# A change to a kernel

A Trainium2 kernel in raw Bass. Each change is traced through the code before it is run; then its result is given, and at the end why.

## The inputs

From the reference program:

~~~python
kernel_name = 'mk_flamingo_gated_d1_seqx_r4_c4e83a'
~~~

The reference program's inputs, by name, type and shape:

~~~text
x: float32 [8, 512, 256]
ctx_1024: float32 [8, 512, 256]
g_xattn: float32 [1]
g_ffn: float32 [1]
L0_xattn_Wq: float32 [256, 256]
L0_xattn_Wk: float32 [256, 256]
L0_xattn_Wv: float32 [256, 256]
L0_xattn_Wo: float32 [256, 256]
L0_ffn_Wg: float32 [256, 8]
L0_ffn_bg: float32 [8]
L0_ffn_W1: float32 [8, 256, 256]
L0_ffn_b1: float32 [8, 256]
L0_ffn_W2: float32 [8, 256, 256]
L0_ffn_b2: float32 [8, 256]
~~~

## The kernel

This version passes the check below. Parts that the changes do not touch are left out, as marked.

~~~python
from contextlib import ExitStack
import concourse.bass as bass
from concourse import mybir
ALU = mybir.AluOpType
ACT = mybir.ActivationFunctionType
AX = mybir.AxisListType
F32 = mybir.dt.float32
BF16 = mybir.dt.bfloat16
I32 = mybir.dt.int32
U32 = mybir.dt.uint32
P = 128
D = 256
KC = D // P
H = 16
EPS = 1e-5
T8 = 8
E = 8
DE = D + E
RING = 8
OUT = 4
EARLY = 2 * RING
SPREAD = 16 * T8
WARM = 7
LATE = 16 * (E // 2) * 3
W1 = KC * D + KC
W1_RING = 4
MEAN, RSTD, TOK = D + E, D + E + 1, D + E + 2
ROW = D + E + 4
C_ID, C_TRI, C_REV, C_BASE, C_TRI8 = 0, P, 2 * P, 2 * P + 8, 2 * P + 16
C_TOK = C_TRI8 + 64
C_NUM = C_TOK + 32
C_BLK = C_NUM + E * 32
C_END = C_BLK + 2
def wait(eng, sem, value):
    if isinstance(value, int) and value <= 0:
        return
    eng.wait_ge(sem, value)
def wait_apart(eng, sem, value, passed):
    if isinstance(value, int) and value <= 0:
        return
    eng.wait_ge(sem, value)
    eng.sem_inc(passed, 1)
class Steps:
    def __init__(self, eng, sem, call, per_call):
        self.eng, self.sem, self.base, self.per, self.at = eng, sem, call * per_call, per_call, 0
    def then(self, ins, passed=None):
        ins.then_inc(self.sem, 1)
        self.at += 1
        assert self.at <= self.per
        if passed is None:
            self.eng.wait_ge(self.sem, self.base + self.at)
        else:
            wait_apart(self.eng, self.sem, self.base + self.at, passed)
def flamingo_block(nc, x, x_t, ctx_t, g_x, g_f, w_kv, w_qg, w_o, wo_t, bg, w1b, w2, b2, consts, out):
    tokens = x.shape[0]
    tiles = tokens // P
    pairs = tiles // 2
    region = P + tokens
    blocks = tiles + E - 1
    last_pair = pairs - 1
    last_batch = pairs // 2 - 1
    early_tiles = 2 * (last_pair - 3)
    assert EARLY * P <= early_tiles * P - E * (P - 1)
    x_v = x.rearrange("(p j) d -> p j d", p=P)
    rows = nc.dram_tensor("routed_rows", (E * region, ROW), F32).ap()
    with ExitStack() as stack:
        def sb(name, shape, dt=F32):
            return stack.enter_context(nc.sbuf_tensor("sb_" + name, shape, dt))
        def ps(name, shape):
            return stack.enter_context(nc.psum_tensor("ps_" + name, shape, F32))
        def sem(name):
            return stack.enter_context(nc.semaphore(name))
        cst = sb("cst", [P, C_END])
        wkv = sb("wkv", [P, 2, KC, D])
# ... lines 75 to 80 left out
        wo_sb = w2_sb[:, 0]
        b2_sb = sb("b2", [P, E, D])
        gates = sb("gates", [P, 2])
        tg = sb("tg", [P, 2])
        gelu_0 = sb("gelu_0", [P, 2])
        tri = sb("tri", [P, P], BF16)
# ... lines 87 to 138 left out
        lap_d = sb("lap_d", [P, 32], BF16)
        skip = sb("skip", [P, 64])
        tab_f = sb("tab_f", [P, 2, 32])
        tab_t = sb("tab_t", [P, 2, 32])
        tab = sb("tab", [P, 2, 64], I32)
        w1_all = sb("w1_all", [P, E, W1])
        w1_sb = [kb[0][:].rearrange("p t f -> p (t f)")[:, W1 * i:W1 * (i + 1)] for i in range(W1_RING)]
        spare = wkv[:].rearrange("p v k c -> p (v k c)")
        xb = [sb(f"xb_{i}", [P, ROW])[:] for i in range(RING - 3)] + [spare[:, ROW * i:ROW * (i + 1)] for i in range(3)]
        xbn = [ct[0][:, i].rearrange("p s t -> p (s t)") for i in range(2)]
        xbt = [ct[1][:, i] for i in range(2)]
        ht = [sb(f"ht_{i}", [P, KC, P]) for i in range(2)]
        yo = [sb(f"yo_{i}", [P, D]) for i in range(2)]
        yf = [y_k[0][:, D * i:D * (i + 1)] for i in range(2)] + [q_n[:, i, :] for i in range(2)]
        tok_i = [sb(f"tok_i_{i}", [P, 1], U32) for i in range(OUT)]
        so = ps("so", [P, 512])
        av = ps("av", [P, 512])
# ... lines 156 to 159 left out
        x_t_ps = [pr[:, 512 * i:512 * i + D] for i in range(2)]
        h_ps = [so[:, 0:D], tr[:, 0:D]]
        y_ps = [av[:, 0:D], to[:, 0:D]]
        lap_ps = qo[:, 960:992]
        def rows_of(j):
            return xs[j // 2][:, 2 * (j % 2):2 * (j % 2) + 2, :]
        def row_numbers(m):
            first = 4 if isinstance(m, int) and m == last_batch else 0
            return pos_i[:, first:first + 4]
        def rank_ps(m, first, end):
            bank = qo[:, 448:512] if isinstance(m, int) and m == last_batch else av
            return bank[:, first:end]
        cst_in, gate_in, late_in = sem("cst_in"), sem("gate_in"), sem("late_in")
        wkv_in, wq_in, wo_in = [sem(f"wkv_in{v}") for v in range(2)], sem("wq_in"), sem("wo_in")
        x_in = [sem(f"x_in{i}") for i in range(2)]
        xt_in = [sem(f"xt_in{i}") for i in range(2)]
        ct_in = [sem(f"ct_in{i}") for i in range(2)]
        kb_in = [sem(f"kb_in{i}") for i in range(2)]
        vb_in = [sem(f"vb_in{i}") for i in range(2)]
        kb_clear = [sem(f"kb_clear{i}") for i in range(2)]
        vb_clear = [sem(f"vb_clear{i}") for i in range(2)]
        const_step, consts_ok, zero_ok = sem("const_step"), sem("consts_ok"), sem("zero_ok")
        tanh_ok, mean_done, wqg_ok = sem("tanh_ok"), sem("mean_done"), sem("wqg_ok")
        wog_done, wog_ok = sem("wog_done"), sem("wog_ok")
        passed_dve, passed_pool = sem("passed_dve"), sem("passed_pool")
        ln_step, ln_var, ln_pow, qn_done = sem("ln_step"), sem("ln_var"), sem("ln_pow"), sem("qn_done")
        q_done, kv_done, k0_done = sem("q_done"), sem("kv_done"), sem("k0_done")
        yq_out, yk_out, yv_out = sem("yq_out"), sem("yk_out"), sem("yv_out")
        score_done = sem("score_done")
        max_done, sub_done, exp_done = sem("max_done"), sem("sub_done"), sem("exp_done")
        at_done, at_out = sem("at_done"), sem("at_out")
        sum_done, inv_done, rt_done = sem("sum_done"), sem("inv_done"), sem("rt_done")
        av_done = sem("av_done")
        om_done = sem("om_done")
        cn_done, ot_done, ot_out, wo_done = sem("cn_done"), sem("ot_done"), sem("ot_out"), sem("wo_done")
        res_step, res_var, res_pow = sem("res_step"), sem("res_var"), sem("res_pow")
        pick_step, oh_done, rank_done = sem("pick_step"), sem("oh_done"), sem("rank_done")
        pos_step, rank_read, pos_done = sem("pos_step"), sem("rank_read"), sem("pos_done")
        routed = sem("routed")
        pad_in = sem("pad_in")
        tab_step, tab_done, turned = sem("tab_step"), sem("tab_done"), sem("turned")
        left_done, taken_step, lap_step = sem("left_done"), sem("taken_step"), sem("lap_step")
        lap_done, lap_spread = sem("lap_done"), sem("lap_spread")
        xb_in = [sem(f"xb_in{i}") for i in range(RING)]
        w1_done = sem("w1_done")
        xbn_done, xbt_done, xbt_out = sem("xbn_done"), sem("xbt_done"), sem("xbt_out")
        h_done, gelu_done = sem("h_done"), sem("gelu_done")
        y_done, yb_done, yf_done = sem("y_done"), sem("yb_done"), sem("yf_done")
        stored = [sem(f"stored{i}") for i in range(OUT)]
        ident = cst[:, C_ID:C_ID + P]
        block = stack.enter_context(nc.Block())
        def slots(eng, pre, slot, end=None, first=2, last=2, step=2):
            pre()
            for k in range(first):
                slot(k, k % step, k // 2)
            with eng.Fori(0, (pairs - first - last) // step) as turn:
                for k in range(first, first + step):
                    slot(step * turn + k, k % step, step // 2 * turn + k // 2)
            for k in range(pairs - last, pairs - 2 if end else pairs):
                slot(k, k % step, k // 2)
            if end:
                end()
        def has(k, shift):
            return not isinstance(k, int) or 0 <= k + shift < pairs
        def block_slots(eng, slot, skew, first=EARLY):
            with eng.Fori(first // RING, blocks // RING) as turn:
                for q in range(RING):
                    slot(RING * turn + q, q, turn)
            for b in range(blocks - blocks % RING, blocks + skew):
                slot(b, b % RING, b // RING)
        def divide(eng, n):
            eng.wait_ge(om_done, n + 1)
            eng.wait_ge(rt_done, n + 1)
            wait(eng, ot_done, n)
            eng.tensor_tensor(cn[:].rearrange("p u h i -> p h u i"), om[:].rearrange("p h (u i) -> p h u i", u=2),
                              rt[:].rearrange("p (u i) -> p u i", u=2).unsqueeze(1).broadcast_to([P, H, 2, H]),
                              ALU.mult).then_inc(cn_done, 1)
        def landed(sems, q, t, ahead, count):
            return sems[(q + ahead) % 2], count * (t + (q + ahead) // 2 + 1)
        def load_x(eng, n, i, count):
            wait(eng, x_in[i], count)
            eng.dma_start(x_sb[:, bass.ds(2 * n, 2), 0:D], x_v[:, bass.ds(2 * n, 2), :]).then_inc(x_in[i], 16)
        def load_ct(eng, n, i):
            wait(eng, kv_done, n - 1 if not isinstance(n, int) or n > 1 else 0)
            eng.dma_start(ct[i][:].rearrange("p a b c -> p (a b c)"),
                          ctx_t[bass.ds(n, 1)].rearrange("a p f -> p (a f)")).then_inc(ct_in[i], 16)
        def load_xt(eng, n, i):
            wait(eng, q_done, n - 1 if not isinstance(n, int) or n > 1 else 0)
            eng.dma_start(xt[i][:].rearrange("p a b c -> p (a b c)"),
                          x_t[bass.ds(n, 1)].rearrange("a p f -> p (a f)")).then_inc(xt_in[i], 16)
        def spread_k(eng, n, i, blocks_of):
            eng.wait_ge(yk_out, n + 1)
            for t in blocks_of:
                eng.dma_start(kb[i][H * t:H * t + H, t, :], y_k[i][H * t:H * t + H, :]).then_inc(kb_in[i], 16)
        def spread_v(eng, n, i, blocks_of):
            wait(eng, av_done, n - 1 if not isinstance(n, int) or n > 1 else 0)
            eng.wait_ge(yv_out, n + 1)
            for t in blocks_of:
                c, s = t // 2, t % 2
                eng.dma_start(vb[i][H * t:H * t + H, 4 * s + c, :], y_v[i][H * t:H * t + H, :]).then_inc(vb_in[i], 16)
        @block.sync
        def _(sp):
            def late_w2(e):
                sp.dma_start(w2_sb[:, bass.ds(e, 2)], w2[:, bass.ds(e, 2)]).then_inc(late_in, 16)
            def late_w1(e):
                sp.dma_start(w1_all[:, bass.ds(e, 2), :], w1b.rearrange("e p f -> p e f")[:, bass.ds(e, 2)]).then_inc(late_in, 16)
            def late_b2(e):
                sp.dma_start(b2_sb[:, bass.ds(e, 2), :].rearrange("p e d -> p (e d)"),
                             b2.rearrange("(e d) -> e d", d=D)[bass.ds(e, 2)].rearrange("e d -> (e d)").partition_broadcast(P)).then_inc(late_in, 16)
                sp.dma_start(rows.rearrange("(e r) w -> r e w", e=E)[0:P, bass.ds(e, 2)],
                             pad_row[:].unsqueeze(1).broadcast_to([P, 2, ROW])).then_inc(pad_in, 16)
            load_ct(sp, 0, 0)
# ... lines 272 to 284 left out
            def slot(k, q):
                spread_k(sp, k + 2, q, range(T8))
                spread_v(sp, k + 2, q, range(T8))
# ... lines 288 to 296 left out
            for k in range(E + 2, pairs - 2):
                late_w1(2 * (k - E - 2))
                spread_k(sp, k + 2, k % 2, range(T8))
                spread_v(sp, k + 2, k % 2, range(0, T8, 2) if k + 2 == last_pair else range(T8))
            def fetch(b, q, turn):
                row = sp.value_load(tab[0:1, 0, bass.ds(b, 1)], min_val=0, max_val=(E - 1) * region + tokens)
                wait(sp, yf_done, b - RING + 1)
                sp.dma_start(xb[q], rows[bass.ds(row, P), :]).then_inc(xb_in[q], 16)
            sp.wait_ge(tab_done, 1)
            sp.wait_ge(routed, 32 * (last_pair - 3))
            for b in range(EARLY):
                fetch(b, b % RING, b // RING)
            sp.wait_ge(tab_done, 2)
            sp.wait_ge(routed, 32 * pairs)
            sp.wait_ge(pad_in, 16 * E // 2)
            block_slots(sp, fetch, 0)
            for i in range(OUT):
                sp.wait_ge(stored[i], 16 * ((blocks + OUT - 1 - i) // OUT))
        @block.tensor
        def _(pe):
            def project_kv(n, i, s):
                for kc in range(KC):
                    last = pe.matmul(pr[:, s * 512:(s + 1) * 512], lhsT=ct[i][:, kc, s, :], rhs=wkv[:, :, kc, :],
                                     start=(kc == 0), stop=(kc == KC - 1))
                if s == 1:
                    last.then_inc(kv_done, 1)
            def project_first(v, s):
                for kc in range(KC):
                    last = pe.matmul(pr[:, 512 * v + D * s:512 * v + D * s + D], lhsT=ct[0][:, kc, s, :],
                                     rhs=wkv[:, v, kc, :], start=(kc == 0), stop=(kc == KC - 1))
                if s == 1:
                    last.then_inc((k0_done, kv_done)[v], 1)
            def project_264(src, w, dst, done, halves=(0, 1)):
                for s in halves:
                    for kc in range(KC):
                        last = pe.matmul(dst[:, s * 512:s * 512 + DE], lhsT=src[:, kc, s, :], rhs=w[:, kc, :],
                                         start=(kc == 0), stop=(kc == KC - 1))
                if 1 in halves:
                    last.then_inc(done, 1)
            def project_q(n, i):
                wait(pe, qn_done, n)
                wait(pe, res_step, 3 * (n - 3) + 1 if not isinstance(n, int) or n > 2 else 0)
                project_264(xt[i], wqg_c, qo, q_done)
            def project_q_last():
                pe.wait_ge(xt_in[1], 16 * (pairs // 2))
                pe.wait_ge(yk_out, pairs)
                pe.wait_ge(yv_out, pairs)
                project_264(xt[1], wqg_c, pr, q_done)
            def scores(n, i):
                pe.wait_ge(yq_out, n + 1)
                wait(pe, sub_done, n)
                for r in range(4):
                    for u in range(2):
                        for q in range(4):
                            b = 16 * u + 4 * q + r
                            last = pe.matmul(so[32 * q:32 * q + 32, r * P:(r + 1) * P],
                                             lhsT=y_q[:, 4 * q + r, u:u + 2, :].rearrange("p a b -> p (a b)"),
                                             rhs=kb[i][:, :, H * b:H * b + H], start=(u == 0), stop=(u == 1))
                last.then_inc(score_done, 1)
            def transpose_a(n):
                pe.wait_ge(exp_done, n + 1)
                wait(pe, at_out, n)
                for r in range(4):
                    last = pe.transpose(tr[:, r * P:(r + 1) * P], pe_x[:, r * P:(r + 1) * P], ident)
                last.then_inc(at_done, 1)
            def values(n, i, batch):
                pe.wait_ge(at_out, n + 1)
                wait(pe, om_done, n)
                if batch is not None:
                    pe.wait_ge(rank_read, 2 * batch + 2)
                for r in range(4):
# ... lines 368 to 374 left out
            def transpose_o(n):
                pe.wait_ge(cn_done, n + 1)
                wait(pe, ot_out, n)
                if isinstance(n, int) and n == 0:
                    pe.wait_ge(wog_ok, 1)
                for kc in range(KC):
                    for u in range(2):
                        q = (kc * 2 + u) * P
                        last = pe.transpose(to[:, q:q + P],
                                            cn[:, u, 8 * kc:8 * kc + 8, :].rearrange("p h i -> p (h i)"), ident)
                last.then_inc(ot_done, 1)
            def project_o(n):
                pe.wait_ge(ot_out, n + 1)
                pe.wait_ge(qn_done, n + 3)
                if isinstance(n, int) and n == 0:
                    pe.wait_ge(wog_ok, 1)
                project_264(ot, wog, qo, wo_done)
            def project_o_13(s):
                if s == 0:
                    pe.wait_ge(ot_out, last_pair - 1)
                    pe.wait_ge(res_step, 3 * (last_pair - 3) + 1)
                project_264(ot, wog, qo, wo_done, (s,))
            def project_o_14(s):
                if s == 0:
                    pe.wait_ge(ot_out, last_pair)
                    pe.wait_ge(qn_done, pairs)
                project_264(ot_14, wog, pr, wo_done, (s,))
            def project_o_15(s):
                if s == 0:
                    pe.wait_ge(ot_out, pairs)
                    pe.wait_ge(res_step, 3 * (last_pair - 2) + 1)
                project_264(ot, wog, qo, wo_done, (s,))
            def ranks(m):
                pe.wait_ge(oh_done, m + 1)
                if not isinstance(m, int) or m < last_batch:
                    pe.wait_ge(om_done, 2 * m + 3 if not isinstance(m, int) or m < last_batch - 1 else pairs)
                pe.matmul(rank_ps(m, 0, 5 * E), lhsT=tri[:], rhs=oh_b[:].rearrange("p s e -> p (s e)"), start=True, stop=False)
                for s in range(4):
                    last = pe.matmul(rank_ps(m, (s + 1) * E, 5 * E), lhsT=ones[:],
                                     rhs=oh_b[:, s].unsqueeze(1).broadcast_to([P, 4 - s, E]), start=False, stop=(s == 3))
                last.then_inc(rank_done, 1)
            def slot(k, q, t):
                pe.wait_ge(*landed(kb_in, q, t, 0, SPREAD))
                scores(k, q)
                if has(k, 2):
                    pe.wait_ge(*landed(ct_in, q, t, 2, 16))
                    pe.wait_ge(yk_out, k + 2)
                    pe.wait_ge(yv_out, k + 2)
                    project_kv(k + 2, q, 0)
                if has(k, -1):
                    transpose_o(k - 1)
                if has(k, 1):
                    pe.wait_ge(*landed(xt_in, q, t, 1, 16))
                    project_q(k + 1, 1 - q)
                transpose_a(k)
                batch = t - 1 if q == 1 and has(k, -3) else None
                if batch is not None:
                    ranks(batch)
                if has(k, 2):
                    project_kv(k + 2, q, 1)
                if has(k, -1):
                    project_o(k - 1)
                if isinstance(k, int) and k == 0:
                    wo_gates()
                pe.wait_ge(*landed(vb_in, q, t, 0, SPREAD))
                values(k, q, batch)
            def wo_gates():
                pe.wait_ge(wo_in, 32)
                for hc in range(KC):
                    for kc in range(KC):
                        last = pe.matmul(to[:, hc * E:(hc + 1) * E], lhsT=wo_sb[:, kc, hc * P:(hc + 1) * P],
                                         rhs=wqg_c[:, kc, D:DE], start=(kc == 0), stop=(kc == KC - 1))
                last.then_inc(wog_done, 1)
            def warm():
                pe.wait_ge(const_step, 1)
                for _ in range(WARM):
                    pe.matmul(av[:, 0:P], lhsT=mean_w[:], rhs=mean_w[:], start=True, stop=True)
            def pre():
# ... lines 453 to 481 left out
                project_o_13(0)
                pe.wait_ge(vb_in[0], SPREAD * (pairs // 2))
                values(n, 0, None)
                pe.wait_ge(kb_in[1], SPREAD * (pairs // 2))
                scores(n + 1, 1)
                transpose_o(n)
                project_o_13(1)
                project_o_14(0)
                transpose_a(n + 1)
                project_o_14(1)
                pe.wait_ge(vb_in[1], SPREAD * (pairs // 2))
                values(n + 1, 1, None)
                pe.wait_ge(late_in, LATE)
                pe.wait_ge(tab_done, 1)
                transpose_b(0, 0)
                transpose_b(1, 1)
                layer1(0, 0, 0)
                transpose_o(n + 1)
                layer1(1, 1, 0)
                transpose_b(2, 0)
                project_o_15(0)
                ranks(last_batch - 1)
                project_o_15(1)
                layer2(0, 0)
                transpose_b(3, 1)
            def transpose_b(b, i):
                pe.wait_ge(xbn_done, b + 1)
                wait(pe, xbt_out, b - 1)
                if isinstance(b, int) and b == 0:
                    pe.wait_ge(res_step, 3 * (last_pair - 1) + 1)
                for kc in range(KC):
                    last = pe.transpose(x_t_ps[i][:, kc * P:(kc + 1) * P], xbn[i][:, kc * P:(kc + 1) * P], ident)
                last.then_inc(xbt_done, 1)
            def layer1(b, q, turn):
                i = q % 2
                pe.wait_ge(xbt_out, b + 1)
                pe.wait_ge(w1_done, b + 1)
                wait(pe, gelu_done, b - 1)
                for ic in range(KC):
                    for kc in range(KC):
                        last = pe.matmul(h_ps[i][:, ic * P:(ic + 1) * P],
                                         lhsT=w1_sb[q % W1_RING][:, kc * D + ic * P:kc * D + (ic + 1) * P],
                                         rhs=xbt[i][:, kc, :], start=(kc == 0), stop=(kc == KC - 1))
                last.then_inc(h_done, 1)
            def layer2(b, i):
                ex = pe.value_load(tab[0:1, 1, bass.ds(b, 1)], min_val=0, max_val=E - 1)
                pe.wait_ge(gelu_done, b + 1)
                wait(pe, yb_done, b - 1)
                if isinstance(b, int) and b == 0:
                    pe.wait_ge(rank_read, 2 * last_batch)
                if isinstance(b, int) and b == 1:
                    pe.wait_ge(ot_out, pairs)
                for ic in range(KC):
                    last = pe.matmul(y_ps[i], lhsT=ht[i][:, ic, :],
                                     rhs=w2_sb[:, bass.ds(ex, 1), ic, :].rearrange("p a d -> p (a d)"),
                                     start=(ic == 0), stop=(ic == KC - 1))
                last.then_inc(y_done, 1)
            def expert_slot(b, q, turn):
                i = q % 2
                known = isinstance(b, int)
                if not known or b < blocks:
                    layer1(b, q, turn)
                if not known or b > 0:
                    layer2(b - 1, 1 - i)
                if not known or b + 2 < blocks:
                    transpose_b(b + 2, i)
            slots(pe, pre, slot, end)
            for b in range(2, EARLY):
                if b == 4:
                    layer1(4, 4, 0)
                    layer2(3, 1)
                    pe.wait_ge(res_step, 3 * last_pair + 1)
                    ranks(last_batch)
                    transpose_b(6, 0)
                else:
                    expert_slot(b, b % RING, b // RING)
                if b == RING + 4:
                    pe.wait_ge(lap_done, 1)
                    pe.matmul(lap_ps, lhsT=ones[:], rhs=lap_d[:], start=True, stop=True).then_inc(lap_spread, 1)
            block_slots(pe, expert_slot, 1)
        @block.scalar
        def _(act):
            def scale_q(n, src=qo):
                act.wait_ge(q_done, n + 1)
                act.wait_ge(ln_pow, n + 1)
                wait(act, yq_out, n)
                act.copy(x_sb[:, bass.ds(2 * n, 2), D:DE], src[:].rearrange("p (s c) -> p s c", s=2)[:, :, D:DE])
                for s in range(2):
                    last = act.activation(q_n[:, s, :], src[:, 512 * s:512 * s + D], ACT.Copy, scale=rstd[:, s:s + 1])
                last.then_inc(qn_done, 1)
            def exps(n):
                act.wait_ge(sub_done, n + 1)
                act.activation(pe_x[:], pe_x[:], ACT.Exp, scale=float(H) ** -0.5).then_inc(exp_done, 1)
            def copy_at(n):
                act.wait_ge(at_done, n + 1)
                wait(act, av_done, n)
                act.copy(at[:, :, 0:3:2, :], tr[:].rearrange("p (a u i) -> p a u i", a=16, u=2)).then_inc(at_out, 1)
            def copy_ot(n, dst=ot):
                act.wait_ge(ot_done, n + 1)
                if dst is ot:
                    wait(act, wo_done, n if not isinstance(n, int) or n < last_pair else n - 1)
                act.copy(dst[:].rearrange("p k s (c t) -> p k (s c) t", c=4),
                         to[:].rearrange("p (k t b) -> p k b t", k=KC, b=T8)).then_inc(ot_out, 1)
            def slot(k, q, t):
                if has(k, 3):
                    load_ct(act, k + 3, 1 - q)
                if has(k, 2):
                    load_x(act, k + 2, q, 16 * (t + 1))
                    load_xt(act, k + 2, q)
                exps(k)
                if has(k, -1):
                    copy_ot(k - 1)
                if has(k, 1):
                    scale_q(k + 1)
                copy_at(k)
            def pre():
# ... lines 598 to 615 left out
                act.wait_ge(gate_in, 48)
                act.activation(tg[:], gates[:], ACT.Tanh).then_inc(tanh_ok, 1)
            def expert_slot(b, q, turn):
                i = q % 2
                known = isinstance(b, int)
                if not known or b < blocks:
                    gelu(b, q)
                if not known or b + 2 < blocks:
                    copy_xbt(b + 2, i)
                if not known and q == RING - W1_RING + 1:
                    act.wait_ge(tab_done, 2)
                if not known or b + 3 < blocks:
                    copy_w1(b + 3, q + 3)
            def copy_w1(b, q):
                ex = act.value_load(tab[0:1, 1, bass.ds(b, 1)], min_val=0, max_val=E - 1)
                wait(act, gelu_done, b - W1_RING + 1)
                act.copy(w1_sb[q % W1_RING], w1_all[:, bass.ds(ex, 1), :].rearrange("p a f -> p (a f)")).then_inc(w1_done, 1)
            def gelu(b, q):
                i = q % 2
                act.wait_ge(h_done, b + 1)
                wait(act, y_done, b - 1)
                for ic in range(KC):
                    last = act.activation(ht[i][:, ic, :], h_ps[i][:, ic * P:(ic + 1) * P], ACT.Gelu,
                                          bias=w1_sb[q % W1_RING][:, KC * D + ic:KC * D + ic + 1])
                last.then_inc(gelu_done, 1)
            def copy_xbt(b, i):
                act.wait_ge(xbt_done, b + 1)
                wait(act, h_done, b - 1)
                act.copy(xbt[i][:].rearrange("p a b -> p (a b)"), x_t_ps[i]).then_inc(xbt_out, 1)
            def end():
# ... lines 646 to 653 left out
                copy_at(n + 1)
                act.activation(gelu_0[:], tg[:], ACT.Gelu)
                act.wait_ge(tab_done, 1)
                act.wait_ge(late_in, LATE)
# ... lines 658 to 666 left out
            copy_w1(3, 3)
            for b in range(1, RING):
                expert_slot(b, b, 0)
            block_slots(act, expert_slot, 0, RING)
        @block.vector
        def _(dve):
            def stats_x_1(n, q, t):
                wait(dve, ln_step, 2 * n)
                dve.wait_ge(x_in[q], 16 * (t + 1))
                for s in range(2):
                    last = dve.bn_stats(st[:, s, :], x_sb[:, bass.ds(2 * n + s, 1), 0:D].rearrange("p a d -> p (a d)"))
                last.then_inc(ln_step, 1)
            def stats_x_2(n):
                wait(dve, ln_pow, n)
                wait_apart(dve, ln_step, 2 * n + 1, passed_dve)
                for s in range(2):
                    last = dve.bn_aggr(mv[:, s, :], st[:, s, :])
                last.then_inc(ln_step, 1)
            def turn_k(n, i):
                dve.wait_ge(kv_done, n + 1)
                dve.transpose(y_k[i][:].rearrange("p (t j) -> p j t", j=H),
                              pr[:].rearrange("p (s v h j) -> p v j s h", s=2, v=2, h=H)[:, 0]).then_inc(yk_out, 1)
            def turn_v(n, i):
                dve.transpose(y_v[i][:].rearrange("p (t h) -> p h t", h=H),
                              pr[:].rearrange("p (s v h j) -> p v h s j", s=2, v=2, h=H)[:, 1]).then_inc(yv_out, 1)
            def turn_first(v):
                dve.wait_ge((k0_done, kv_done)[v], 1)
                part = pr[:, 512 * v:512 * v + 512]
                if v == 0:
                    dve.transpose(y_k[0][:].rearrange("p (t j) -> p j t", j=H),
                                  part.rearrange("p (s h j) -> p j s h", s=2, h=H)).then_inc(yk_out, 1)
                else:
                    dve.transpose(y_v[0][:].rearrange("p (t h) -> p h t", h=H),
                                  part.rearrange("p (s h j) -> p h s j", s=2, h=H)).then_inc(yv_out, 1)
            def turn_q(n):
                dve.wait_ge(qn_done, n + 1)
                wait(dve, score_done, n)
                dve.transpose(y_q[:, :, 0:3:2, :].rearrange("p a u i -> p i u a"),
                              q_n[:].rearrange("p s (h i) -> p i s h", h=H)).then_inc(yq_out, 1)
            def scores_of():
                return so[:].rearrange("p (t j) -> p t j", j=H)
            def largest(n):
                dve.wait_ge(score_done, n + 1)
                dve.tensor_reduce(mx[:], scores_of(), AX.X, ALU.max).then_inc(max_done, 1)
            def shift(n):
                wait(dve, at_done, n)
                dve.wait_ge(max_done, n + 1)
                dve.tensor_tensor(pe_x[:].rearrange("p (t j) -> p t j", j=H), scores_of(),
                                  mx[:].unsqueeze(2).broadcast_to([P, 32, H]), ALU.subtract).then_inc(sub_done, 1)
            def sums(n):
                dve.wait_ge(exp_done, n + 1)
                dve.tensor_reduce(sm[:], pe_x[:].rearrange("p (t j) -> p t j", j=H), AX.X, ALU.add).then_inc(sum_done, 1)
            def invert(n):
                dve.wait_ge(sum_done, n + 1)
                wait(dve, rt_done, n)
                dve.reciprocal(rs[:].rearrange("p (r s c) -> p r c s", r=4, s=2),
                               sm[:].rearrange("p (r c s) -> p r c s", r=4, s=2)).then_inc(inv_done, 1)
            def turn_inverse(n):
                dve.wait_ge(inv_done, n + 1)
                wait(dve, cn_done, n)
                dve.transpose(rt[:], rs[:]).then_inc(rt_done, 1)
            def turn_o(n):
                wait(dve, cn_done, n)
                dve.wait_ge(av_done, n + 1)
                dve.transpose(om[:], av[:].rearrange("p (t h) -> p h t", h=H)).then_inc(om_done, 1)
            def residual(n, j, src=qo):
                if isinstance(n, int) and n == last_pair - 1:
                    dve.wait_ge(routed, 32 * (n - 2))
                else:
                    wait(dve, routed, 32 * (n - 3) if not isinstance(n, int) or n > 3 else 0)
                if isinstance(n, int) and n == 0:
                    dve.wait_ge(tanh_ok, 1)
                dve.wait_ge(wo_done, n + 1)
                dve.scalar_tensor_tensor(rows_of(j)[:, :, 0:DE], src[:].rearrange("p (s c) -> p s c", s=2)[:, :, 0:DE],
                                         tg[:, 0:1], x_sb[:, bass.ds(2 * n, 2), :], ALU.mult, ALU.add).then_inc(res_step, 1)
            def stats_1(n, j):
                dve.wait_ge(res_step, 3 * n + 1)
                for s in range(2):
                    last = dve.bn_stats(st1[:, s, :], rows_of(j)[:, s, 0:D])
                last.then_inc(res_step, 1)
            def stats_2(n, j):
                wait_apart(dve, res_step, 3 * n + 2, passed_dve)
                for s in range(2):
                    last = dve.bn_aggr(rows_of(j)[:, s, MEAN:RSTD + 1], st1[:, s, :])
                last.then_inc(res_step, 1)
            def wide(ap):
                return ap.unsqueeze(1).broadcast_to([P, 4, E])
            def deep(ap):
                return ap.unsqueeze(2).broadcast_to([P, 4, E])
            def pick_1(m, xs):
                dve.wait_ge(res_pow, 2 * m + 2)
                dve.tensor_tensor(lg[:], xs[:, :, D:DE], deep(xs[:, :, RSTD]), ALU.mult).then_inc(pick_step, 1)
                dve.tensor_copy(xs[:, :, TOK], cst[:, bass.ds(C_TOK + 4 * m, 4)])
            def pick_2(m):
                dve.wait_ge(pick_step, 6 * m + 1)
                dve.tensor_tensor(lg[:], lg[:], wide(bg_sb[:]), ALU.add).then_inc(pick_step, 1)
            def pick_3(m):
                dve.wait_ge(pick_step, 6 * m + 2)
                dve.tensor_reduce(lm[:], lg[:], AX.X, ALU.max).then_inc(pick_step, 1)
            def pick_4(m):
                dve.wait_ge(pick_step, 6 * m + 3)
                dve.tensor_tensor(le[:], lg[:], deep(lm[:]), ALU.is_equal).then_inc(pick_step, 1)
            def pick_5(m):
                dve.wait_ge(pick_step, 6 * m + 4)
                dve.tensor_tensor(le[:], le[:], wide(cst[:, C_REV:C_REV + E]), ALU.mult).then_inc(pick_step, 1)
            def pick_6(m):
                dve.wait_ge(pick_step, 6 * m + 5)
                dve.tensor_reduce(lw[:], le[:], AX.X, ALU.max).then_inc(pick_step, 1)
            def pick_7(m):
                dve.wait_ge(pick_step, 6 * m + 6)
                wait(dve, rank_done, m)
                dve.tensor_tensor(oh_b[:, 0:4, :], le[:], deep(lw[:]), ALU.is_equal).then_inc(oh_done, 1)
            def read_ranks(m):
                dve.wait_ge(rank_done, m + 1)
                dve.tensor_tensor(rb[:], rank_ps(m, 0, 4 * E).rearrange("p (s e) -> p s e", s=4), wide(base[:]), ALU.add).then_inc(rank_read, 1)
            def place_1(m):
                dve.wait_ge(rank_read, 2 * m + 1)
                dve.tensor_tensor(base[:], rank_ps(m, 4 * E, 5 * E), base[:], ALU.add).then_inc(rank_read, 1)
                dve.tensor_tensor(rb[:], rb[:], oh_b[:, 0:4, :], ALU.mult).then_inc(pos_step, 1)
            def place_2(m):
                dve.wait_ge(pos_step, 2 * m + 1)
                dve.tensor_reduce(pos[:], rb[:], AX.X, ALU.add).then_inc(pos_step, 1)
            def place_3(m):
                dve.wait_ge(pos_step, 2 * m + 2)
                if not isinstance(m, int) or m < last_batch:
                    wait(dve, routed, 64 * m)
                dve.tensor_copy(row_numbers(m), pos[:]).then_inc(pos_done, 1)
            b_num, b_rows = cst[:, C_BLK:C_BLK + 1], cst[:, C_BLK + 1:C_BLK + 2]
            def tab_wait(which, step):
                dve.wait_ge(tab_step, 8 * which + step)
            def tab_1(which, batches_placed):
                dve.wait_ge(rank_read, 2 * batches_placed)
                dve.tensor_scalar(fin[:], base[:], -float(P), None, ALU.add)
                dve.scalar_tensor_tensor(nbm[:], base[:].unsqueeze(2).broadcast_to([P, E, 32]), (1.0 - P, 0.0)[which],
                                         cst[:, C_NUM:C_NUM + E * 32].rearrange("p (e m) -> p e m", e=E),
                                         ALU.add, ALU.is_gt).then_inc(tab_step, 1)
            def tab_2(which):
                tab_wait(which, 1)
                dve.tensor_reduce(nb[:], nbm[:], AX.X, ALU.add).then_inc(tab_step, 1)
            def tab_2b():
                tab_wait(1, 2)
                dve.tensor_tensor(nb[:], nb[:], taken[:], ALU.subtract).then_inc(left_done, 1)
                dve.wait_ge(left_done, 1)
            def tab_3(which):
                tab_wait(which, 2)
                dve.scalar_tensor_tensor(org[:], nb[:], float(P), start[:] if which else cst[:, C_BASE:C_BASE + E],
                                         ALU.mult, ALU.add)
                dve.tensor_tensor(cmm[:], nb[:].unsqueeze(1).broadcast_to([P, E, E]),
                                  cst[:, C_TRI8:C_TRI8 + 64].rearrange("p (a b) -> p a b", a=E), ALU.mult).then_inc(tab_step, 1)
            def tab_4(which):
                tab_wait(which, 3)
                dve.tensor_reduce(cum[:, 0, :], cmm[:], AX.X, ALU.add).then_inc(tab_step, 1)
            def tab_5(which):
                tab_wait(which, 4)
                dve.tensor_scalar(past[:], cum[:, 0, :], b_num, None, ALU.is_le)
                dve.scalar_tensor_tensor(org[:], cum[:, 0, :], -float(P), org[:], ALU.mult, ALU.add)
                dve.tensor_tensor(cum[:, 1, :], cum[:, 0, :], nb[:], ALU.subtract).then_inc(tab_step, 1)
            def tab_6(which):
                tab_wait(which, 5)
                dve.tensor_tensor(slack[:], org[:], fin[:], ALU.subtract)
                dve.tensor_reduce(tab_f[:, 1, 0:1], past[:], AX.X, ALU.add)
                dve.scalar_tensor_tensor(at_row[:], org[:], b_rows, fin[:], ALU.add, ALU.min)
                dve.scalar_tensor_tensor(mine[:], cum[:, 1, :], b_num, past[:], ALU.is_le, ALU.subtract).then_inc(tab_step, 1)
            def tab_7(which):
                tab_wait(which, 6)
                dve.tensor_scalar(tab_f[:, 1, 0:1], tab_f[:, 1, 0:1], float(E - 1), None, ALU.min)
                dve.tensor_tensor(at_row[:], at_row[:], mine[:], ALU.mult).then_inc(tab_step, 1)
            def tab_8(which):
                tab_wait(which, 7)
                dve.tensor_reduce(tab_f[:, 0, 0:1], at_row[:], AX.X, ALU.add).then_inc(tab_step, 1)
            def tab_9(which):
                tab_wait(which, 8)
                dve.transpose(tab_t[:].rearrange("p a b -> p (a b)"),
                              tab_f[:].rearrange("p a b -> p (a b)")).then_inc(turned, 1)
            def tab_10(which):
                dve.wait_ge(turned, which + 1)
                first, count = ((0, EARLY), (EARLY, 32))[which]
                dve.tensor_copy(tab[:, :, first:first + count], tab_t[:, :, 0:count]).then_inc(tab_done, 1)
            def taken_1():
                tab_wait(0, 5)
                dve.tensor_scalar(cum_e[:], cum[:], float(EARLY), None, ALU.min).then_inc(taken_step, 1)
            def taken_2():
                dve.wait_ge(taken_step, 1)
                dve.tensor_tensor(taken[:], cum_e[:, 0, :], cum_e[:, 1, :], ALU.subtract).then_inc(taken_step, 1)
            def taken_3():
                dve.wait_ge(taken_step, 2)
                dve.scalar_tensor_tensor(start[:], taken[:], float(P), cst[:, C_BASE:C_BASE + E],
                                         ALU.mult, ALU.add).then_inc(taken_step, 1)
            def lap_1():
                dve.wait_ge(tab_done, 2)
                dve.scalar_tensor_tensor(past[:], slack[:], b_rows, mine[:], ALU.add, ALU.mult).then_inc(lap_step, 1)
            def lap_2():
                dve.wait_ge(lap_step, 1)
                dve.tensor_reduce(lap[:], past[:], AX.X, ALU.add).then_inc(lap_step, 1)
            def lap_3():
                dve.wait_ge(lap_step, 2)
                dve.tensor_scalar(lap_d[:], cst[:, C_ID:C_ID + 32], lap[:], None, ALU.mult).then_inc(lap_done, 1)
            def lap_4():
                dve.wait_ge(lap_spread, 1)
                dve.tensor_scalar(skip[:, EARLY:EARLY + 32], lap_ps, b_num, 2.0 * tokens, ALU.is_gt, ALU.mult).then_inc(lap_step, 1)
            def norm_b(b, q, turn):
                i = q % 2
                dve.wait_ge(xb_in[q], 16 * (turn + 1))
                wait(dve, xbt_done, b - 1)
                dve.tensor_scalar(xbn[i][:], xb[q][:, 0:D], xb[q][:, MEAN:MEAN + 1], xb[q][:, RSTD:RSTD + 1],
                                  ALU.subtract, ALU.mult).then_inc(xbn_done, 1)
            def finish(b, q, nth):
                i, j = q % 2, q % OUT
                ex = dve.value_load(tab[0:1, 1, bass.ds(b, 1)], min_val=0, max_val=E - 1)
                dve.wait_ge(y_done, b + 1)
                wait(dve, stored[j], 16 * nth)
                dve.tensor_tensor(yo[i][:], y_ps[i],
                                  b2_sb[:, bass.ds(ex, 1), :].rearrange("p a d -> p (a d)"), ALU.add).then_inc(yb_done, 1)
                dve.tensor_tensor(tok_i[j][:], xb[q][:, TOK:TOK + 1], skip[:, bass.ds(b, 1)], ALU.add)
                dve.wait_ge(yb_done, b + 1)
                dve.scalar_tensor_tensor(yf[j], yo[i][:], tg[:, 1:2], xb[q][:, 0:D], ALU.mult, ALU.add).then_inc(yf_done, 1)
            def slot(k, c, t):
                batch = t - 1 if c % 2 == 1 and has(k, -3) else None
                q = c % 2
                j1, j2, rows_b = (c - 1) % 4, (c - 2) % 4, xs[(c - 3) % 4 // 2]
                if has(k, -1):
                    turn_o(k - 1)
                if has(k, -2):
                    stats_1(k - 2, j2)
                    stats_2(k - 2, j2)
                largest(k)
                shift(k)
                sums(k)
                if batch is not None:
                    pick_1(batch, rows_b)
                invert(k)
                if batch is not None:
                    pick_2(batch)
                turn_inverse(k)
                if batch is not None:
                    pick_3(batch)
                    pick_4(batch)
                    pick_5(batch)
                    pick_6(batch)
                    pick_7(batch)
                if has(k, 1):
                    turn_q(k + 1)
                if batch is not None:
                    read_ranks(batch)
                    place_1(batch)
                if has(k, 2):
                    stats_x_1(k + 2, q, t + 1)
                if batch is not None:
                    place_2(batch)
                    place_3(batch)
                if has(k, 2):
                    wait_k(q, t)
                    turn_k(k + 2, q)
                    stats_x_2(k + 2)
                    wait_v(q, t)
                    turn_v(k + 2, q)
                if isinstance(k, int) and k == 0:
                    setup_late()
                if has(k, -1):
                    residual(k - 1, j1)
            def end():
                n, m = last_pair - 1, last_batch - 1
                turn_o(n - 1)
                stats_1(n - 2, (n - 2) % 4)
# ... lines 931 to 979 left out
                place_2(m)
                stats_1(n + 1, (n + 1) % 4)
                place_3(m)
                stats_2(n + 1, (n + 1) % 4)
            def wait_k(q, t):
                dve.wait_ge(*landed(kb_in, q, t, 0, SPREAD))
            def wait_v(q, t):
                dve.wait_ge(*landed(vb_in, q, t, 0, SPREAD))
            def pre():
                dve.memset(mean_w[:], 1.0 / D).then_inc(const_step, 1)
                dve.memset(neg_half[:], -0.5)
                dve.memset(ones[:], 1.0)
                dve.memset(y_q[:, :, 1, :], 0.0)
                dve.memset(at[:, :, 1, :], 0.0).then_inc(zero_ok, 1)
                dve.memset(kb[0][:].rearrange("p t f -> p (t f)"), 0.0).then_inc(kb_clear[0], 1)
                for i in range(2):
                    dve.memset(xs[i][:, :, TOK + 1], 0.0)
                dve.memset(oh_b[:, 4, :], 0.0)
                dve.memset(tab_f[:], 0.0)
                dve.memset(skip[:], 0.0)
                dve.memset(pad_row[:], 0.0).then_inc(const_step, 1)
                turn_first(0)
                dve.wait_ge(wq_in, 16)
                dve.wait_ge(mean_done, 1)
                dve.tensor_tensor(wqg_c[:], wqg[:], qo[:, 0:DE].unsqueeze(1).broadcast_to([P, KC, DE]),
                                  ALU.subtract).then_inc(wqg_ok, 1)
                stats_x_1(0, 0, 0)
                stats_x_2(0)
                turn_first(1)
                stats_x_1(1, 1, 0)
                stats_x_2(1)
                turn_q(0)
                turn_k(1, 1)
                turn_v(1, 1)
                dve.wait_ge(cst_in, 16)
                dve.tensor_copy(tri[:], cst[:, C_TRI:C_TRI + P])
                dve.wait_ge(const_step, 2)
                dve.tensor_copy(base[:], cst[:, C_BASE:C_BASE + E])
                dve.memset(pad_row[:, TOK:TOK + 1], 2.0 * tokens).then_inc(consts_ok, 1)
            def setup_late():
                dve.wait_ge(wo_in, 32)
                dve.wait_ge(wog_done, 1)
                dve.tensor_copy(wog[:, :, D:DE], to[:, 0:KC * E].rearrange("p (c e) -> p c e", c=KC)).then_inc(wog_ok, 1)
            def expert_slot(b, q, turn):
                known = isinstance(b, int)
                if not known or b + 3 < blocks:
                    norm_b(b + 3, (q + 3) % RING, turn + (q + 3) // RING)
                if not known or b > 0:
                    finish(b - 1, (q - 1) % RING, RING // OUT * turn + (q - 1) // OUT)
            slots(dve, pre, slot, end, first=6, step=4)
            dve.wait_ge(late_in, LATE)
            m = last_batch
            expert_slot(1, 1, 0)
            pick_1(m, xs[m % 2])
            pick_2(m)
            expert_slot(2, 2, 0)
            pick_3(m)
            pick_4(m)
            pick_5(m)
            pick_6(m)
            pick_7(m)
            expert_slot(3, 3, 0)
            expert_slot(4, 4, 0)
            read_ranks(m)
            place_1(m)
            place_2(m)
            place_3(m)
            expert_slot(5, 5, 0)
            tab_1(1, m + 1)
            tab_2(1)
            expert_slot(6, 6, 0)
            tab_2b()
            tab_3(1)
            tab_4(1)
            expert_slot(7, 7, 0)
            tab_5(1)
            tab_6(1)
            for b in range(RING, RING + 2):
                expert_slot(b, b % RING, b // RING)
                if b == RING:
                    tab_7(1)
                    tab_8(1)
                else:
                    tab_9(1)
                    tab_10(1)
            for b in range(RING + 2, EARLY):
                if b == RING + 3:
                    lap_1()
                    lap_2()
                    lap_3()
                if b == RING + 6:
                    lap_4()
                expert_slot(b, b % RING, b // RING)
            dve.wait_ge(lap_step, 3)
            block_slots(dve, expert_slot, 1)
        @block.gpsimd
        def _(pool):
            def pow_x(n):
                wait(pool, qn_done, n)
                wait_apart(pool, ln_step, 2 * n + 2, passed_pool)
                pool.tensor_scalar(ve[:], mv[:, :, 1], EPS, None, ALU.add).then_inc(ln_var, 1)
                pool.wait_ge(ln_var, n + 1)
                pool.tensor_tensor(rstd[:], ve[:], neg_half[:], ALU.pow).then_inc(ln_pow, 1)
            def pow_x1(n, j):
                wait(pool, res_pow, n)
                wait_apart(pool, res_step, 3 * n + 3, passed_pool)
                pool.tensor_scalar(ve1[:], rows_of(j)[:, :, RSTD], EPS, None, ALU.add).then_inc(res_var, 1)
                pool.wait_ge(res_var, n + 1)
                pool.tensor_tensor(rows_of(j)[:, :, RSTD], ve1[:], neg_half[:], ALU.pow).then_inc(res_pow, 1)
            def route_tile(j, s, batch):
                c = 2 * (j % 2) + s
                pool.indirect_dma_start(rows, bass.IndirectOffsetOnAxis(ap=row_numbers(batch)[:, c:c + 1], axis=0),
                                        rows_of(j)[:, s, :], None).then_inc(routed, 16)
            def route(j, batch):
                wait_apart(pool, pos_done, batch + 1, passed_pool)
                for s in range(2):
                    route_tile(j, s, batch)
            def route_nth(batch, i):
                if i == 0:
                    wait_apart(pool, pos_done, batch + 1, passed_pool)
                route_tile(2 * (batch % 2) + i // 2, i % 2, batch)
            def slot(k, c, t):
                if has(k, -1):
                    divide(pool, k - 1)
                if has(k, -2):
                    pow_x1(k - 2, (c - 2) % 4)
                if has(k, -4):
                    route(c, t - 2)
                if has(k, 2):
                    pow_x(k + 2)
# ... lines 1110 to 1120 left out
            def pre():
                pool.memset(vb[0][:].rearrange("p t f -> p (t f)"), 0.0).then_inc(vb_clear[0], 1)
                pool.memset(kb[1][:].rearrange("p t f -> p (t f)"), 0.0).then_inc(kb_clear[1], 1)
                pool.wait_ge(zero_ok, 1)
                pow_x(0)
                pool.memset(vb[1][:].rearrange("p t f -> p (t f)"), 0.0).then_inc(vb_clear[1], 1)
                pow_x(1)
            def store(b, q, turn):
                j = q % OUT
                wait_apart(pool, yf_done, b + 1, passed_pool)
                pool.indirect_dma_start(out, bass.IndirectOffsetOnAxis(ap=tok_i[j][:, 0:1], axis=0),
                                        yf[j], None, bounds_check=tokens - 1, oob_is_err=False).then_inc(stored[j], 16)
            slots(pool, pre, slot, end, first=4, last=4, step=4)
            for b in range(EARLY):
                store(b, b % RING, b // RING)
                if b in (1, 2):
                    route_nth(last_batch - 1, 1 + b)
# ... lines 1138 to 1140 left out
def kernel(x, ctx_1024, g_xattn, g_ffn, L0_xattn_Wq, L0_xattn_Wk, L0_xattn_Wv, L0_xattn_Wo, L0_ffn_Wg,
# ... lines 1142 to 1153 left out
    def chunked(w):
        return np.moveaxis(w.reshape(w.shape[:-2] + (KC, P, w.shape[-1])), -3, -2)
# ... lines 1156 to 1181 left out
    aps = [nc.dram_tensor(k, v.shape, mybir.dt.from_np(v.dtype), kind="ExternalInput").ap() for k, v in ins.items()]
    out = nc.dram_tensor("out_rows", (tokens, D), F32, kind="ExternalOutput").ap()
# ... lines 1184 to 1187 left out
~~~

## The check

Each version is built for the chip and then run in the instruction-level simulator with its race detector on. The run must end, and the outputs must be finite and agree with the reference within bounds. A version can fail by a data race, a semaphore race, a deadlock, NaN or inf, wrong values, a read of memory that it has not written, or a refusal by the build. The simulator fills memory that was never written with NaN and refuses most reads of bytes that still belong to an earlier tile. The race detector takes semaphore waits and drains, with what follows from them, as order. Queue order serves between TensorE's matmuls and transposes, except in the row-tile case below; on another engine it does not order a compute instruction's write after an earlier compute instruction's read, whatever the distance. It also counts as data races, when nothing orders them, two engines on one PSUM bank and 32-partition quadrant, reads included; two matmuls from different row tiles of one tiling mode into one bank and quadrant; and two Pool instructions in which different Q7 cores both read or both write the same 16 partitions, the cores being counted from each operand's start partition. A wait on an engine's compute instruction covers its earlier compute instructions. Most reads of SBUF or PSUM bytes last written under another tensor's name are refused, padding included.

## Change 1, to the kernel above

~~~diff
--- before.py
+++ after.py
@@ -20,10 +20,11 @@
 OUT = 4
 EARLY = 2 * RING
 SPREAD = 16 * T8
-WARM = 7
+WARM = 9
 LATE = 16 * (E // 2) * 3
 W1 = KC * D + KC
 W1_RING = 4
+AHEAD = 3
 MEAN, RSTD, TOK = D + E, D + E + 1, D + E + 2
 ROW = D + E + 4
 C_ID, C_TRI, C_REV, C_BASE, C_TRI8 = 0, P, 2 * P, 2 * P + 8, 2 * P + 16
@@ -204,7 +205,7 @@
         w1_done = sem("w1_done")
         xbn_done, xbt_done, xbt_out = sem("xbn_done"), sem("xbt_done"), sem("xbt_out")
         h_done, gelu_done = sem("h_done"), sem("gelu_done")
-        y_done, yb_done, yf_done = sem("y_done"), sem("yb_done"), sem("yf_done")
+        y_done, yb_done, yf_done, yl_done = sem("y_done"), sem("yb_done"), sem("yf_done"), sem("yl_done")
         stored = [sem(f"stored{i}") for i in range(OUT)]
         ident = cst[:, C_ID:C_ID + P]
         block = stack.enter_context(nc.Block())
@@ -526,7 +527,10 @@
             def layer2(b, i):
                 ex = pe.value_load(tab[0:1, 1, bass.ds(b, 1)], min_val=0, max_val=E - 1)
                 pe.wait_ge(gelu_done, b + 1)
-                wait(pe, yb_done, b - 1)
+                if isinstance(b, int) and b > blocks - AHEAD + 1:
+                    pe.wait_ge(yf_done, b - 1)
+                else:
+                    wait(pe, yb_done, b - 1)
                 if isinstance(b, int) and b == 0:
                     pe.wait_ge(rank_read, 2 * last_batch)
                 if isinstance(b, int) and b == 1:
@@ -880,6 +884,20 @@
                 dve.tensor_tensor(tok_i[j][:], xb[q][:, TOK:TOK + 1], skip[:, bass.ds(b, 1)], ALU.add)
                 dve.wait_ge(yb_done, b + 1)
                 dve.scalar_tensor_tensor(yf[j], yo[i][:], tg[:, 1:2], xb[q][:, 0:D], ALU.mult, ALU.add).then_inc(yf_done, 1)
+            def prepare(b):
+                i, j = b % 2, b % OUT
+                x_b = xb[b % RING]
+                ex = dve.value_load(tab[0:1, 1, b:b + 1], min_val=0, max_val=E - 1)
+                dve.wait_ge(yf_done, b - 1)
+                dve.wait_ge(stored[j], 16 * (b // OUT))
+                dve.scalar_tensor_tensor(yo[i][:], b2_sb[:, bass.ds(ex, 1), :].rearrange("p a d -> p (a d)"), tg[:, 1:2],
+                                         x_b[:, 0:D], ALU.mult, ALU.add).then_inc(yl_done, 1)
+                dve.tensor_tensor(tok_i[j][:], x_b[:, TOK:TOK + 1], skip[:, b:b + 1], ALU.add)
+            def finish_ahead(b):
+                i, j = b % 2, b % OUT
+                dve.wait_ge(y_done, b + 1)
+                dve.wait_ge(yl_done, b - (blocks - AHEAD) + 1)
+                dve.scalar_tensor_tensor(yf[j], y_ps[i], tg[:, 1:2], yo[i][:], ALU.mult, ALU.add).then_inc(yf_done, 1)
             def slot(k, c, t):
                 batch = t - 1 if c % 2 == 1 and has(k, -3) else None
                 q = c % 2
@@ -1024,8 +1042,12 @@
                 known = isinstance(b, int)
                 if not known or b + 3 < blocks:
                     norm_b(b + 3, (q + 3) % RING, turn + (q + 3) // RING)
-                if not known or b > 0:
+                if known and b > blocks - AHEAD:
+                    finish_ahead(b - 1)
+                elif not known or b > 0:
                     finish(b - 1, (q - 1) % RING, RING // OUT * turn + (q - 1) // OUT)
+                if known and blocks - AHEAD <= b < blocks:
+                    prepare(b)
             slots(dve, pre, slot, end, first=6, step=4)
             dve.wait_ge(late_in, LATE)
             m = last_batch
~~~

### Trace

1. The hunks in diff order:
 - `WARM` goes from 7 to 9. This touches the warm-up matmuls into `av[:, 0:P]` and the new constant `AHEAD = 3`.
 - A semaphore `yl_done` is added.
 - `layer2` waits on `yf_done` instead of `yb_done` for late integer `b`. It guards `y_ps[i]` (`av` or `to`).
 - `prepare` and `finish_ahead` are added on Vector. They touch `yo`, `tok_i`, `yf`, `xb`, `b2_sb`, `skip`, `tab`, `tg`, `y_ps`, `stored`, `y_done`, `yl_done` and `yf_done`.
 - Vector's `expert_slot` chooses `finish_ahead` for the last blocks and calls `prepare`.

2. Sizes. The names `project_o_13/14/15` go with `last_pair - 2`, `last_pair - 1` and `last_pair`, so `pairs = 16`, `tiles = 32`, `tokens = 4096`, `blocks = 39`, and `blocks - AHEAD = 36`. `block_slots` runs `Fori(2, 4)`, which is b = 16..31, then static b = 32..39 on Vector (skew 1). The blocks 36..38 are therefore all Python ints on both Vector and TensorE.

3. `WARM`. The two extra matmuls repeat `pe.matmul(av[:, 0:P], lhsT=mean_w[:], ...)` with start and stop set and no increment, so no count moves. `mean_w` is guarded by `const_step` 1, its memset's increment. Does another engine touch `av` meanwhile? The printed readers are `turn_o`, which waits `av_done`, and `read_ranks`, which waits `rank_done`. Both follow later matmuls on the same queue. Part of `pre` is left out, but nothing printed counts these matmuls. Closed.

4. Semaphores. The printed code holds just under 100, and the Trainium skill (PSUM and overview pages aside, its quick reference) gives 256 per core. One more fits.

5. Vector schedule near the end.
 - b = 35: `norm_b(38)`, then `finish(34)`.
 - b = 36: no `norm_b`. `36 > 36` is false, so `finish(35)`, then `prepare(36)`.
 - b = 37: `finish_ahead(36)`, `prepare(37)`.
 - b = 38: `finish_ahead(37)`, `prepare(38)`.
 - b = 39: `finish_ahead(38)`, and `39 < 39` is false, so no prepare.
 Every block gets exactly one finish. `yf_done` ends at 39 and `yb_done` ends at 36. Static early calls (b = 1..15) and loop calls take the old path, because `known and ...` is false for them.

6. Does anything still wait for `yb_done` above 36? In `layer2(37)`, `37 > blocks - AHEAD + 1 = 37` is false, so it waits `yb_done >= 36`, which is `finish(35)`'s first instruction. That is the reader of `y_ps[1]` for block 35, so the bank is free. `layer2(36)` waits 35, from `finish(34)`. `layer2(38)` takes the new branch: `yf_done >= 37`, reached by `finish_ahead(36)`, the reader of `y_ps[0] = av[:, 0:D]`. No off-by-one appears, and no wait is stranded in the printed lines.

7. Is there a cycle? `finish_ahead(36)` needs `y_done >= 37`, from `layer2(36)`, which needs `yb_done` 35 and `gelu_done` 37. `finish_ahead(37)` needs `layer2(37)`, which needs `yb_done` 36. `finish_ahead(38)` needs `layer2(38)`, which needs `yf_done` 37. Each points to earlier work. `prepare(36)` waits `stored[0] >= 16 * 9 = 144`. Stores of blocks 0, 4, ..., 32 make nine, and store 32 needs only `yf_done >= 33`. `prepare(37)` and `prepare(38)` wait 144 on `stored[1]` and `stored[2]`, from stores 33 and 34, needing `yf_done` 34 and 35. All are issued earlier. The pool's later store loop is in lines left out and is unchanged.

8. `yo` reuse. Could `prepare` overwrite `yo[i]` while the previous read runs? `prepare(36)` writes `yo[0]`, last read by `finish(34)`'s second step. It waits `yf_done >= 35`, exactly that. `prepare(37)` writes `yo[1]`, last read by `finish(35)`, and waits 36. `prepare(38)` writes `yo[0]`, read by `finish_ahead(36)`, and waits 37. Each read-before-write is ordered by a semaphore rather than queue order.

9. `yo` read after write. `finish_ahead(36)` waits `yl_done >= 36 - 36 + 1 = 1`, for 37 it waits 2, for 38 it waits 3. `prepare` increments once each, on the instruction that writes `yo`. The Trainium skill's Vector page warns that the drain does not make a same-engine read-after-write safe, and this wait supplies the order.

10. `tok_i[j]` and `yf[j]`. Store 32 reads `tok_i[0]` and `yf[0]`, and `prepare(36)` waits its full 144 before either rewrite. `finish_ahead` has no `stored` wait itself, but it follows `prepare` on the same queue, which has already stalled there. Is the new `tok_i` visible to store 36? It waits `yf_done >= 37`, and a wait on an engine's compute instruction covers its earlier compute instructions, which include the `tok_i` write. Only one store per `stored` semaphore is in flight, so 144 cannot be met by mixed completions.

11. Inputs of `prepare`.
 - `xb[36 % 8 = 4]`, `xb[5]` and `xb[6]` were waited by `norm_b(36)` to `norm_b(38)` at b = 33..35 with `xb_in[q] >= 80`. No fetch of block 44 or later exists, so nothing overwrites them.
 - `b2_sb` is covered by Vector's `wait_ge(late_in, LATE)`.
 - `skip[:, 36..38]` lies inside the written columns 16..47, and `lap_step` 3 was waited.
 - `tab` columns up to 47 are written by `tab_10(1)`, and `lap_1` waited `tab_done` 2.
 - `tg` was already read by every residual.

12. Legality. `prepare` uses two SBUF tensors and a `[P, 1]` scalar, all starting at partition 0. `finish_ahead` has one PSUM input, `y_ps[i]`, and one SBUF input `yo`, within the one-PSUM-input limit of the skill's PSUM page. Shapes are `[P, D]` in both `scalar_tensor_tensor` instructions. Three `value_load`s replace the three of `finish(36..38)`, so the register demand is not raised.

13. PSUM banks. `finish_ahead(36)` reads `av` while TensorE may run `layer2(37)` in `to`, `layer1` in `so`/`tr`, as the earlier finishes did. The next writer of `av` is held by step 6. `finish_ahead(37)` reads `to`, and no later `layer2` writes it. Closed.

14. Values. Old: `(y + b2) * tg + x`. New: `y * tg + (b2 * tg + x)`. These are equal up to fp32 rounding. The expert index comes from the same `tab[0, 1, b]`.

15. Weighing. No fault was found. The riskiest new access is `layer2(38)` overwriting `av` while `finish_ahead(36)` could be reading it. `pe.wait_ge(yf_done, b - 1)` with value 37 closes it. Next is the `yo[0]` rewrite, closed by `dve.wait_ge(yf_done, b - 1)`. The forecast is a pass, with small doubt from the omitted lines.

Verdict before the run: it passes the check (chance of passing: 94 in 100).

### Result

The version passed the check. It also gave the right result on a Trainium2 chip.

## Why change 1 passed

A near version deadlocked:

~~~text
DeadlockException: Deadlock detected!
simulate(): machine quiescent with 5 timeline(s) still parked — deadlock:
  The program has branches, so an instruction said to be still to come may never run.
  Core 0: PE is stuck at I-6174 (FusedRegOps, just before kernel.py:536): yb_done (Sem190) is 36 and must be >= 37. Everything found on this core that adds to it has run; DVE I-5380 (TensorTensor, kernel.py:879) is the last in program order.
  Core 0: DVE is stuck at I-5454 (EventSemaphore, just before kernel.py:897): y_done (Sem189) is 38 and must be >= 39. PE I-2708 (Matmult, kernel.py:536) would add 1, but comes 3 instructions after I-6174, where PE is stuck.
[cut]
~~~

From that version to this one:

~~~diff
--- before.py
+++ after.py
@@ -528,5 +528,8 @@
                 ex = pe.value_load(tab[0:1, 1, bass.ds(b, 1)], min_val=0, max_val=E - 1)
                 pe.wait_ge(gelu_done, b + 1)
-                wait(pe, yb_done, b - 1)
+                if isinstance(b, int) and b > blocks - AHEAD + 1:
+                    pe.wait_ge(yf_done, b - 1)
+                else:
+                    wait(pe, yb_done, b - 1)
                 if isinstance(b, int) and b == 0:
                     pe.wait_ge(rank_read, 2 * last_batch)
~~~

`finish_ahead` signals `yf_done` and not `yb_done`, so blocks 36 to 38 add nothing to `yb_done`. With `blocks` 39, `finish` runs for blocks 0 to 35 and `yb_done` stops at 36.

`layer2(37)` still waits `yb_done` >= 36, which `finish(35)` meets. `layer2(38)` would need 37. The line `if isinstance(b, int) and b > blocks - AHEAD + 1` sends it to `pe.wait_ge(yf_done, b - 1)` instead. The value 37 comes from `finish_ahead(36)`, the last reader of `y_ps[0]` before `layer2(38)` writes it, so the wait both ends and protects `av[:, 0:D]`.

The near version kept `wait(pe, yb_done, b - 1)` for every block. Its message matches: PE is stuck because `yb_done` "is 36 and must be >= 37", with everything that adds to it already run, I-5380 being the last. DVE I-5454 then waits for `y_done` 39, which is `finish_ahead(38)` waiting for `layer2(38)`.

The rule comes from the code and the message: a wait must name a semaphore that still reaches the waited value once the consumer is replaced. The other new orders hold too. `prepare` waits `yf_done` and `stored[j]` before it rewrites `yo[i]` and `tok_i[j]`, and `finish_ahead` waits `yl_done` 1, 2 and 3 before it reads `yo[i]`.

The trace in hindsight. The forecast was right. Step 6 decided it: it found 37 > 37 false for `layer2(37)`, and `yf_done` 37 for `layer2(38)`. Step 5 supplied the count of 36 for `yb_done`, which the near version's message confirms. A statement of step 3 is false: it calls `turn_o` and `read_ranks` the printed readers of `av`, but `place_1` reads it through `rank_ps`, and `finish` and `finish_ahead` read it through `y_ps[0]`. They too follow waits (`rank_read`, `y_done`) that only later matmuls can bring about, so its conclusion stands. Step 2 took `pairs` 16 from function names, a guess; the message's 37 and 39 agree with `blocks` 39. Step 7 rested on Pool's later store loop, and step 3 on part of `pre`, both left out. The simulator pass settles these for the checker, and the chip run gave the right result.

To carry over. When the last blocks of a loop get a different consumer that signals another semaphore, count where the old semaphore stops and check each producer's wait on it up to the last block. The replacement wait must cover the actual last reader of the buffer that the producer rewrites.
